# A change to a kernel

A Trainium2 kernel in raw Bass. Each change is traced through the code before it is run; then its result is given, and at the end why.

## The inputs

The reference program's inputs, by name, type and shape:

~~~text
x: float32 [1, 256, 256]
ctx_768: float32 [1, 4096, 192]
mask_1x1xSxS2_bk0: bool [1, 1, 256, 4096]
L0_xattn_ln_gamma: float32 [256]
L0_xattn_ln_beta: float32 [256]
L0_xattn_Wq: float32 [256, 1024]
L0_xattn_Wkv: float32 [192, 2048]
L0_xattn_Wo: float32 [1024, 256]
L0_xattn_bo: float32 [256]
L0_attn_Wqkv_w: float32 [768, 256]
L0_attn_Wqkv_b: float32 [768]
L0_attn_proj: float32 [24, 16]
L0_attn_out_w: float32 [256, 256]
L0_attn_out_b: float32 [256]
L0_ffn_w_q: float32 [2048, 256]
L0_ffn_keys: float32 [8, 64, 2, 128]
L0_ffn_expert_down: float32 [4096, 256]
L0_ffn_expert_up: float32 [4096, 256]
L0_ffn_norm_w: float32 [256]
L1_xattn_Wq: float32 [256, 256]
L1_xattn_bq: float32 [256]
L1_xattn_Wk: float32 [192, 256]
L1_xattn_bk: float32 [256]
L1_xattn_Wv: float32 [192, 256]
L1_xattn_bv: float32 [256]
L1_attn_wq: float32 [256, 256]
L1_attn_bq: float32 [256]
L1_attn_wk: float32 [256, 256]
L1_attn_bk: float32 [256]
L1_attn_wv: float32 [256, 256]
L1_attn_bv: float32 [256]
L1_attn_wo: float32 [256, 256]
L1_attn_bo: float32 [256]
L1_ffn_W_gate_router: float32 [256, 8]
L1_ffn_expert_bias: float32 [8]
L1_ffn_Wg: float32 [8, 256, 192]
L1_ffn_Wu: float32 [8, 256, 192]
L1_ffn_Wd: float32 [8, 192, 256]
L1_ffn_Wg_s: float32 [256, 192]
L1_ffn_Wu_s: float32 [256, 192]
L1_ffn_Wd_s: float32 [192, 256]
~~~

## The kernel

This version passes the check below. Parts that the changes do not touch are left out, as marked.

~~~python
from contextlib import ExitStack
import numpy as np
import concourse.bass as bass
from concourse import mybir
ACT = mybir.ActivationFunctionType
ALU = mybir.AluOpType
AX = mybir.AxisListType
F32 = mybir.dt.float32
BF16 = mybir.dt.bfloat16
U32 = mybir.dt.uint32
I32 = mybir.dt.int32
U8 = mybir.dt.uint8
P = 128
T = 256
TT = T // P
D = 256
DC = D // P
CD = 192
S2 = 4096
BLK = 512
NBLK = S2 // BLK
KT_PER = BLK // P
XH, XD = 16, 64
XP = XH // 2
MASKED = -1e30
LH, LM = 16, 24
EXPERTS = 4096
# ... lines 28 to 33 stand in the diff
REM = FF - P
MOE_ORDER = (0, 1, 9, 2, 3, 10, 4, 5, 11, 6, 7, 12, 13, 8)
RING = (3, 4, 5, 6)
ACCS = ((0, 1), (7, 2))
UNITS = 2 * S2 // 1024
COLUMNS = ["L0_xattn_ln_gamma", "L0_xattn_ln_beta", "L0_ffn_norm_w", "L1_xattn_bq", "L1_attn_bq", "L1_attn_bk"]
EPS, RMS_EPS = 1e-5, 1e-6
SCALE_AND_EPS = [(1 + EPS, EPS * EPS), (1.0, EPS), (1 + RMS_EPS, EPS * RMS_EPS), (1.0, EPS), (1.0, EPS), (1.0, EPS)]
ROWS = ["L0_xattn_bo", "L0_attn_v_b", "L0_attn_out_b", "L1_attn_bv", "L1_attn_bo"]
class Chain:
    def __init__(self, eng, sem):
        self.eng, self.sem, self.n = eng, sem, 0
    def __call__(self, ins):
        self.n += 1
        ins.then_inc(self.sem, 1)
        self.eng.wait_ge(self.sem, self.n)
def build(nc, a, out):
    with ExitStack() as ctx:
        def sb(name, shape, dt=F32):
# ... lines 53 to 59 stand in the diff
        x_res = sb("x_res", [P, TT, D])
        xn = sb("xn", [P, TT, D])
        xnT = sb("xnT", [P, DC, T])
        bn = sb("bn", [P, TT, 6])
        mv = sb("mv", [P, TT, 2])
        rstd = sb("rstd", [P, TT])
        var = sb("var", [P, TT])
        root = sb("root", [P, TT])
        newton = sb("newton", [P, TT])
        columns = sb("columns", [P, len(COLUMNS) * DC])
        rows = sb("rows", [P, len(ROWS) * D])
        def column(name, c):
            k = COLUMNS.index(name) * DC + c
            return columns[:, k:k + 1]
        def row(name):
            k = ROWS.index(name) * D
            return rows[:, k:k + D].unsqueeze(1).to_broadcast([P, TT, D])
        region_a = sb("region_a", [P, 14336])
        region_g = sb("region_g", [P, 8192])
        keys = region_a[:, 0:4096].rearrange("p (m n) -> p m n", m=XP)
# ... lines 80 to 82 left out
        o_acc = region_g[:, 0:2048].rearrange("p (m n) -> p m n", m=XP)
        prob = region_g[:, 2048:4096].rearrange("p (b e k) -> p b e k", b=2, e=2)
        mask_w = region_g[:, 6144:8192]
        oT = region_g[:, 2048:4096].rearrange("p (c n) -> p c n", c=8)
# ... lines 87 to 103 left out
        def part(region, at, size):
            return region[:, at:at + size]
        q2T = part(region_a, 0, 1024).rearrange("p (c n) -> p c n", c=4)
        k2T = part(region_a, 1024, 1024).rearrange("p (c n) -> p c n", c=4)
        q2sq = part(region_a, 2048, 1024).rearrange("p (c n) -> p c n", c=4)
        k2sq = part(region_a, 3072, 1024).rearrange("p (c n) -> p c n", c=4)
        fq = part(region_a, 4096, 1024).rearrange("p (t h m) -> p t h m", t=TT, h=LH)
        fk = part(region_a, 5120, 1024).rearrange("p (t h m) -> p t h m", t=TT, h=LH)
        fqT = part(region_a, 6144, 1024).rearrange("p (c n) -> p c n", c=4)
        fkT = part(region_a, 7168, 1024).rearrange("p (c n) -> p c n", c=4)
        p2 = part(region_a, 8192, 4096).rearrange("p (b g t k) -> p b g t k", b=2, g=4, t=TT)
        p2T = [part(region_a, at, 2048).rearrange("p (g k) -> p g k", g=4) for at in (12288, 2048)]
        mixed = part(region_g, 0, 3072).rearrange("p (b g n) -> p b g n", b=2, g=4)
        v2 = part(region_g, 3072, TT * LH * 32).rearrange("p (t h d) -> p t h d", t=TT, h=LH)
        lin = part(region_g, 4672, TT * D).rearrange("p (t h d) -> p t h d", t=TT, h=LH)
        pvhT = part(region_g, 5184, 2048).rearrange("p (c w n) -> p c w n", c=4, w=2)
        att = part(region_g, 4160, TT * D).rearrange("p (t h d) -> p t h d", t=TT, h=LH)
        att_flat = part(region_g, 4160, TT * D).rearrange("p (t n) -> p t n", t=TT)
        attT = sb("attT", [P, DC, T])
        w_q3 = part(region_d, 0, 4096).rearrange("p (g d) -> p g d", g=2 * EH)
        keysT = part(region_u, 4224, 1024)
        downT = region_d[:, :].rearrange("p (c e) -> p c e", c=DC)
# ... lines 126 to 131 stand in the diff
        iota_h = part(region_a, 6400, GS * P // 2).bitcast(BF16).rearrange("p (l s) -> p l s", s=GS)
        chosen_h = part(region_a, 7424, 5 * P // 2).bitcast(BF16).rearrange("p (k n) -> p k n", k=5)
        rest_w = part(region_a, 7744, P)
        iota = part(region_a, 5120, P)
        chosenT = part(region_a, 5248, 3 * P).rearrange("p (s n) -> p s n", s=3)
        top = part(region_a, 5632, TT * 2 * EH * 8).rearrange("p (t g k) -> p t g k", t=TT, g=2 * EH)
        top_i = part(region_a, 5888, TT * 2 * EH * 8).bitcast(U32).rearrange("p (t g k) -> p t g k", t=TT, g=2 * EH)
        top_f = part(region_a, 6144, TT * 2 * EH * 8).rearrange("p (t g k) -> p t g k", t=TT, g=2 * EH)
        pairs = part(region_a, 0, TT * EH * 64).rearrange("p (t h k) -> p t h k", t=TT, h=EH)
        pick = part(region_a, 1024, 512).rearrange("p (k j) -> p k j", j=8)
        best = part(region_a, 2048, P).rearrange("p (t k) -> p t k", t=TT)
        best_i = part(region_a, 2176, P).bitcast(U32).rearrange("p (t k) -> p t k", t=TT)
        rank_i = part(region_a, 2304, 2 * P).bitcast(U32).rearrange("p (s t k) -> p s t k", s=2, t=TT)
        rank = part(region_a, 2560, 2 * P).rearrange("p (s t k) -> p s t k", s=2, t=TT)
        side = part(region_a, 2816, 2 * P).rearrange("p (s t k) -> p s t k", s=2, t=TT)
# ... lines 147 to 153 stand in the diff
        wv4b = part(qT_flat, 1154, D)[0:CD - P + 1]
        ctxT_a = region_d[:, 0:S2]
        ctxT_b = region_d[:, S2:2 * S2]
        ctx_rows = part(region_a, 8192, S2 // P * CD).rearrange("p (k d) -> p k d", k=S2 // P)
        q4T = part(region_g, 0, 512).rearrange("p (c n) -> p c n", c=DC)
        qk_a = part(region_g, 512, T)
        qk_b = part(region_g, 768, P)
        p4 = part(region_g, 1024, 2048).rearrange("p (b k) -> p b k", b=2)
        p4T = part(region_g, 3072, 2048).rearrange("p (b k) -> p b k", b=2)
        o4 = part(region_g, 5120, TT * CD).rearrange("p (t d) -> p t d", t=TT)
        o4T_a = part(region_g, 5504, T)
        o4T_b = part(region_g, 5760, T)[0:CD - P + 1]
        nm4_half = sb("nm4_half", [P, TT, 2])
        nm4_run = sb("nm4_run", [P, TT])
        q_bk4 = sb("q_bk4", [P, TT])
        shift4 = sb("shift4", [P, TT])
        nm4_new = sb("nm4_new", [P, TT])
        diff4 = sb("diff4", [P, UNITS])
        alpha4 = sb("alpha4", [P, UNITS])
# ... lines 173 to 175 left out
        q5T = part(region_g, 0, 512).rearrange("p (c n) -> p c n", c=DC)
        k5T = part(region_g, 512, 512).rearrange("p (c n) -> p c n", c=DC)
        v5 = part(region_g, 1024, 512).rearrange("p (t n) -> p t n", t=TT)
        s5 = part(region_g, 1536, 512).rearrange("p (t n) -> p t n", t=TT)
        p5 = part(region_g, 2048, 512).rearrange("p (t n) -> p t n", t=TT)
        p5T = part(region_g, 2560, 512)
        keep5 = part(region_g, 6016, 512).rearrange("p (t n) -> p t n", t=TT)
        fill5 = part(region_g, 6528, 512).rearrange("p (t n) -> p t n", t=TT)
# ... lines 184 to 189 left out
        silu6 = part(region_g, 4096, 4 * T).rearrange("p (b n) -> p b n", b=4)
        h6 = part(region_g, 512, FT * T).rearrange("p (m n) -> p m n", m=FT)
# ... lines 192 to 257 left out
        sim_psum, down_psum, gelu_ready, chosen_ready, chosenT_psum = (
            sem(n) for n in ("sim_psum", "down_psum", "gelu_ready", "chosen_ready", "chosenT_psum"))
        hit_ready, hot_ready, mixw_psum, hidden_ready = (
            sem(n) for n in ("hit_ready", "hot_ready", "mixw_psum", "hidden_ready"))
# ... lines 262 to 274 left out
        def refine_rstd(dve, step):
            step(nc.vector.reciprocal(rstd[:, :], root[:, :]))
            step(nc.vector.scalar_tensor_tensor(newton[:, :], var[:, :], -0.5, rstd[:, :], ALU.mult, ALU.mult))
            step(nc.vector.tensor_tensor(newton[:, :], newton[:, :], rstd[:, :], ALU.mult))
            step(nc.vector.scalar_tensor_tensor(rstd[:, :], newton[:, :], 1.5, rstd[:, :], ALU.add, ALU.mult))
# ... lines 280 to 282 left out
        def layer_norm(dve, step, src, dst, after):
# ... lines 284 to 289 left out
            nc.vector.tensor_scalar(var[:, :], mv[:, :, 1], *SCALE_AND_EPS[norms[0]], ALU.mult, ALU.add).then_inc(var_ready, 1)
# ... lines 291 to 293 left out
            for t in range(TT):
                ins = nc.vector.tensor_scalar(dst[:, t], src(t), mv[:, t, 0:1], rstd[:, t:t + 1],
                                              ALU.subtract, ALU.mult)
                ins.then_inc(after, 1)
        def within(b, last):
            return nc.s_assert_within(b, 0, last)
        def kept(t):
            return x_res[:, t]
        def summed(banks):
            return lambda t: bank[banks[t]][:, 0:D]
        def add_residual(banks):
            for t in range(TT):
                nc.tensor.matmul(bank[banks[t]][:, 0:D], lhsT=ident[:, :], rhs=x_res[:, t, :], start=True, stop=False)
        def turn_xn(pe, nth, into, spare=0, spare_bank=7):
            for k in range(spare):
                nc.tensor.transpose(bank[spare_bank][:, k % 4 * P:(k % 4 + 1) * P], ident[:, :], ident[:, :])
            for t in range(TT):
                pe.wait_ge(xn_ready, TT * (nth - 1) + t + 1)
                for c in range(DC):
                    mm = nc.tensor.transpose(into[c][:, t * P:(t + 1) * P],
                                             xn[:, t, c * P:(c + 1) * P], ident[:, :])
                    if t == TT - 1:
                        mm.then_inc(xnT_psum, 1)
        def turn_and_project(pe, nth, src, banks, w, into):
            add_residual(into)
            pe.wait_ge(att_ready, nth)
            for c in range(DC):
                for t in range(TT):
                    mm = nc.tensor.transpose(bank[banks[c]][:, t * P:(t + 1) * P], src[:, t, c * P:(c + 1) * P],
                                             ident[:, :])
# ... lines 324 to 335 left out
        def keep_first(act, nth, banks):
            act.wait_ge(xn_ready, TT * nth - 1)
            nc.scalar.copy(x_res[:, 0], bank[banks[0]][:, 0:D]).then_inc(x_ready, 1)
        def keep_second(banks):
            nc.vector.tensor_copy(x_res[:, 1], bank[banks[1]][:, 0:D]).then_inc(x_ready, 1)
        block = ctx.enter_context(nc.Block())
        @block.sync
        def _(sp):
            sp.dma_start(x_res[:, :, :], a["x"].rearrange("(t p) d -> p t d", p=P)).then_inc(x_in, 16)
            sp.dma_start(ident[:, :], a["ident"]).then_inc(ident_in, 16)
# ... lines 346 to 351 left out
            for k in range(2):
                own, cols = slice(64 * k, 64 * k + 64), slice(1024 * k, 1024 * k + 1024)
                sp.dma_start(wkv[own, 1, cols], a["Wkv"][P:CD, cols]).then_inc(wkv_in, 16)
            sp.wait_ge(range_set, 1)
            first = sp.value_load(rng_i[0:1, 0:1], min_val=0, max_val=NBLK - 1)
            def load_block(b):
                sp.dma_start(ctx_a[:, :], a["ctxT"][0:P, bass.ds(b * BLK, BLK)]).then_inc(ctx_landed, 16)
                for k in range(2):
                    sp.dma_start(ctx_b[64 * k:64 * k + 64, :], a["ctxT"][P:CD, bass.ds(b * BLK, BLK)]
# ... lines 361 to 365 left out
            with sp.Fori(0, n_blocks) as i:
# ... lines 367 to 381 left out
            for c in range(2):
                sp.dma_start(up[:, c * 16:(c + 1) * 16], a["up"].rearrange("(h l) d -> l h d", l=P)[:, c * 16:(c + 1) * 16]
# ... lines 384 to 388 left out
            sp.dma_start(ctx_rows, a["ctx"].rearrange("(k p) d -> p k d", p=P)).then_inc(ctx_rows_in, 16)
            sp.wait_ge(down_psum, ET // 2)
# ... lines 391 to 411 left out
        def _(pe):
# ... lines 413 to 415 left out
            for k in range(14):
                nc.tensor.transpose(bank[3][:, k % 4 * P:(k % 4 + 1) * P], ident[:, :], ident[:, :])
# ... lines 418 to 431 left out
            def keys_and_values(p):
                own, s = slice(p * P, (p + 1) * P), slot_of("kv", p)
                half, k = p // KT_PER, p % KT_PER
                cols = slice(1024 + half * 512, 1024 + half * 512 + 512)
                tile = slice(k * P, (k + 1) * P)
                nc.tensor.matmul(bank[2 * s][:, :], lhsT=wkv[:, 0, own], rhs=ctx_a[:, :], start=True, stop=False)
                nc.tensor.matmul(bank[2 * s + 1][:, :], lhsT=ctx_a[:, tile], rhs=wkv[:, 0, cols],
                                 start=True, stop=False)
                nc.tensor.matmul(bank[2 * s][:, :], lhsT=wkv[0:64, 1, own], rhs=ctx_b[0:64, :],
# ... lines 441 to 449 left out
            def turn(p, t, base16, base32):
                u = 2 * p + t
                for e in range(2):
                    pe.wait_ge(prob_ready, base32 + (2 * u + e + 3))
                    pe.wait_ge((pT_even, pT_odd)[e], base16 + (u + 3))
                    for k in range(KT_PER):
                        mm = nc.tensor.transpose(bank[4 + e][:, k * P:(k + 1) * P],
                                                 prob[:, u % 2, e, k * P:(k + 1) * P], ident[:, :])
                    mm.then_inc(pT_psum, 1)
            def values(p, base8, base16):
# ... lines 460 to 462 left out
                for t in range(TT):
                    nc.tensor.transpose(into[:, T + t * P:T + (t + 1) * P],
                                        alpha[:, m, t].rearrange("p e d -> p (e d)"), ident[:, :])
# ... lines 466 to 475 left out
            with pe.Fori(0, n_blocks) as i:
                base8 = pe.snap(i * 8)
                base16 = pe.snap(i * 16)
                base32 = pe.snap(i * 32)
                base48 = pe.snap(i * 48)
                def scores(p, t):
# ... lines 482 to 490 left out
                    for e in range(2):
                        own = slice(64 * e, 64 * e + 64)
                        mm = nc.tensor.matmul(bank[2 * s + e][:, :], lhsT=qT[own, p, t * P:(t + 1) * P],
                                              rhs=keys[own, p, :], start=True, stop=True)
# ... lines 495 to 514 left out
            for t in range(TT):
                mm = nc.tensor.transpose(bank[0][:, t * P:(t + 1) * P], l_rep[:, t].rearrange("p g k -> p (g k)"),
                                         ident[:, :])
# ... lines 518 to 522 left out
            for j in range(2):
                for g in range(4):
                    own = slice(32 * g, 32 * g + 32)
                    mm = nc.tensor.matmul(bank[g][:, j * T:(j + 1) * T], lhsT=pick_pair[own, j, :], rhs=l_T[own, :],
# ... lines 527 to 563 left out
            def scores2(c):
# ... lines 565 to 568 left out
                for t in range(TT):
                    for g in range(4):
                        mm = nc.tensor.matmul(bank[4 + g][:, t * T:(t + 1) * T],
                                              lhsT=of_head(q2T, g, c, slice(t * P, (t + 1) * P)),
                                              rhs=of_head(k2T, g, c, slice(0, T)), start=True, stop=True)
# ... lines 574 to 589 left out
            def turn2(c, g):
# ... lines 591 to 594 left out
                for j in range(TT):
                    for t in range(TT):
                        mm = nc.tensor.transpose(bank[g % 2][:, (2 * j + t) * P:(2 * j + t + 1) * P],
                                                 p2[:, c % 2, g, t, j * P:(j + 1) * P], ident[:, :])
# ... lines 599 to 601 left out
            def values2(c):
# ... lines 603 to 606 left out
                for j in range(TT):
                    for g in range(4):
                        mm = nc.tensor.matmul(head_rows(c, g, slice(0, T)), lhsT=v2[:, j, 4 * c + g, :],
                                              rhs=p2T[c % 2][:, g, j * T:(j + 1) * T], start=j == 0, stop=j == TT - 1)
                mm.then_inc(pv2_psum, 1)
            def products(c):
# ... lines 613 to 616 left out
                for j, cols in ((0, slice(0, T)), (1, slice(P, T))):
                    for g in range(4):
                        mm = nc.tensor.matmul(bank[4 + g][:, j * T:j * T + T - j * P],
                                              lhsT=of_head(fkT, g, c, slice(j * P, (j + 1) * P)),
# ... lines 621 to 623 left out
            def mixed_values(c):
                pe.wait_ge(mix_ready, 4 * (c + 1))
                for g in range(4):
                    nc.tensor.matmul(head_rows(c, g, slice(T, 2 * T)), lhsT=v2[:, 0, 4 * c + g, :],
                                     rhs=mixed[:, c % 2, g, 0:T], start=True, stop=False)
                for g in range(4):
                    mm = nc.tensor.matmul(head_rows(c, g, slice(T + P, 2 * T)), lhsT=v2[:, 1, 4 * c + g, :],
                                          rhs=mixed[:, c % 2, g, T:T + P], start=False, stop=True)
                mm.then_inc(hv_psum, 1)
            def turn_features(f, first):
                for c in range(4):
                    for t in range(TT):
                        mm = nc.tensor.transpose(bank[first + c // 2][:, (c % 2) * T + t * P:(c % 2) * T + (t + 1) * P],
                                                 f[:, t, 4 * c:4 * c + 4, :].rearrange("p h m -> p (h m)"), ident[:, :])
                    if c % 2:
                        mm.then_inc(fT_psum, 1)
            def turn_back(c):
                pe.wait_ge(pvhT_ready, c + 1)
                for w in range(2):
                    for t in range(TT):
                        dst = bank[4 + 2 * w + t][:, c * P:(c + 1) * P] if c < 3 else bank[w][:, t * P:(t + 1) * P]
                        mm = nc.tensor.transpose(dst, pvhT[:, c, w, t * P:(t + 1) * P], ident[:, :])
# ... lines 646 to 680 left out
            for k in range(10):
                nc.tensor.transpose(bank[2][:, k % 4 * P:(k % 4 + 1) * P], ident[:, :], ident[:, :])
# ... lines 683 to 686 left out
            pe.wait_ge(x_ready, 3)
            for t in range(TT):
                for half in range(2):
                    for c in range(DC):
                        mm = nc.tensor.matmul(bank[2 + 2 * t + half][:, :], lhsT=xnT[:, c, t * P:(t + 1) * P],
                                              rhs=w_sim[:, c, half * 512:(half + 1) * 512],
                                              start=c == 0, stop=c == DC - 1)
                    mm.then_inc(sim_psum, 1)
            pe.wait_ge(experts_in, 32)
            for e in range(ET):
                b = e // 2
                if e % 2 == 0 and b >= 4:
                    pe.wait_ge(gelu_ready, b - 3)
                for c in range(DC):
                    mm = nc.tensor.matmul(bank[(6, 7, 0, 1)[b % 4]][:, (e % 2) * T:(e % 2 + 1) * T],
                                          lhsT=downT[:, c, e * P:(e + 1) * P], rhs=xnT[:, c, :],
                                          start=c == 0, stop=c == DC - 1)
                if e % 2:
                    mm.then_inc(down_psum, 1)
# ... lines 706 to 736 stand in the diff
            pe.wait_ge(xnT_ready, 8)
            pe.wait_ge(x_ready, 5)
            for m in range(DC):
                for c in range(DC):
                    mm = nc.tensor.matmul(bank[2][:, m * T:(m + 1) * T], lhsT=wq4[:, c, m * P:(m + 1) * P],
                                          rhs=xnT[:, c, :], start=c == 0, stop=c == DC - 1)
            mm.then_inc(q4_psum, 1)
            pe.wait_ge(q4_ready, 2)
            for c in range(DC):
                mm = nc.tensor.matmul(bank[3][:, 0:T], lhsT=wk4T[:, c, 0:P], rhs=q4T[:, c, :],
                                      start=c == 0, stop=c == DC - 1)
            mm.then_inc(qk4_psum, 1)
            for c in range(DC):
                for t in range(TT):
                    mm = nc.tensor.matmul(bank[4][64 * t:64 * t + 64, 0:P], lhsT=wk4T[:, c, P:CD],
                                          rhs=q4T[:, c, t * P:(t + 1) * P], start=c == 0, stop=c == DC - 1)
            mm.then_inc(qk4_psum, 1)
            for t in range(TT):
                for c in range(DC):
# ... lines 756 to 762 left out
            def keys4(i, half):
                return slice(i * 1024 + half * 512, i * 1024 + half * 512 + 512)
# ... lines 765 to 770 left out
            def scores4_b(i, half, t):
                own = slice(64 * t, 64 * t + 64)
                return nc.tensor.matmul(bank[2 * t + half][:, :], lhsT=qk_b[own, :], rhs=ctxT_b[own, keys4(i, half)],
                                        start=False, stop=True)
            def turn4(u):
                for half in range(2):
# ... lines 777 to 779 left out
                    for k in range(4):
                        mm = nc.tensor.transpose(bank[4 + half][:, k * P:(k + 1) * P],
                                                 p4[:, u % 2, half * 512 + k * P:half * 512 + (k + 1) * P], ident[:, :])
# ... lines 783 to 813 left out
            for t in range(TT):
                mm = nc.tensor.transpose(bank[0][:, t * P:(t + 1) * P], o4[:, t, 0:P], ident[:, :])
            mm.then_inc(o4T_psum, 1)
            for t in range(TT):
                mm = nc.tensor.transpose(bank[1][0:CD - P, t * P:(t + 1) * P], o4[:, t, P:CD], ident[:, :])
# ... lines 819 to 847 left out
            for t in range(TT):
                pe.wait_ge(p5_ready, t + 1)
                for j in range(TT):
                    mm = nc.tensor.transpose(bank[0][:, (2 * t + j) * P:(2 * t + j + 1) * P], p5[:, t, j * P:(j + 1) * P],
                                             ident[:, :])
# ... lines 853 to 873 left out
            def gate_and_up(n):
# ... lines 875 to 878 left out
                for w, at in ((wg6, 0), (wu6, T)):
                    for c in range(DC):
                        mm = nc.tensor.matmul(bank[b][0:size, at:at + T], lhsT=w[:, c, m * P:m * P + size],
                                              rhs=xnT[:, c, :], start=c == 0, stop=c == DC - 1)
                mm.then_inc(up6_psum, 1)
            def down_pair(j):
# ... lines 885 to 889 left out
                for t in range(TT):
                    tokens, into = slice(t * P, (t + 1) * P), slice(t * D, (t + 1) * D)
# ... lines 892 to 894 left out
                    for k in range(2):
                        own = slice(REM * k, REM * k + REM)
                        mm = nc.tensor.matmul(bank[ACCS[j % 2][k]][:, into], lhsT=h6[own, 9 + j, tokens],
                                              rhs=wd6[own, 9 + j, :], start=False, stop=True)
# ... lines 899 to 913 left out
        def _(act):
# ... lines 915 to 932 left out
            with act.Fori(0, n_blocks) as i:
                base8 = act.snap(i * 8)
                base16 = act.snap(i * 16)
                base32 = act.snap(i * 32)
# ... lines 937 to 939 left out
                def exps(p, t):
# ... lines 941 to 949 left out
                    nc.scalar.activation(alpha[:, p, t], m_diff[:, p, t, :].unsqueeze(2).to_broadcast([P, 2, XD]), ACT.Exp
# ... lines 951 to 992 left out
            def exps2(c, g):
                h = 4 * c + g
                act.wait_ge(s2_ready, h + 1)
                for t in range(TT):
                    own = p2[:, c % 2, g, t, :]
                    ins = nc.scalar.activation(own, own, ACT.Exp, scale=-1.0, bias=nm2[:, t, h:h + 1],
# ... lines 999 to 1040 left out
            for b in range(ET // 2):
                act.wait_ge(down_psum, b + 1)
                nc.scalar.activation(hidden[:, 2 * b:2 * b + 2, :],
# ... lines 1044 to 1106 left out
        def _(dve):
# ... lines 1108 to 1123 left out
            def find_range():
# ... lines 1125 to 1129 left out
                step(nc.vector.tensor_tensor(ends.rearrange("p (k b) -> p k b", k=2),
                                             counted.unsqueeze(1).to_broadcast([1, 2, NBLK]),
                                             blk_ends[:, :].rearrange("p (k b) -> p k b", k=2), ALU.mult))
# ... lines 1133 to 1135 left out
                step(nc.vector.tensor_scalar(rng[:, 3 * NBLK + 4:3 * NBLK + 5], minus_n, -1.0, 1.0, ALU.mult, ALU.max))
# ... lines 1137 to 1143 left out
            step(nc.vector.tensor_tensor(is_row[:, :], is_row[:, :], any_q[:, :], ALU.mult))
# ... lines 1145 to 1149 left out
            def add_sums(p, base8, base16):
                m, nth = p % XP, base8 + (p + 3)
                dve.wait_ge(alpha_ready, base16 + (2 * p + 6))
                nc.vector.tensor_tensor(l_run[:, m], l_run[:, m], alpha[:, m, :, :, 0], ALU.mult).then_inc(l_scaled, 1)
                dve.wait_ge(l_scaled, nth)
                nc.vector.tensor_tensor(l_run[:, m], l_run[:, m], l_blk[:, m], ALU.add).then_inc(l_added, 1)
            def add_values(p, base8):
                m, nth, turned = p % XP, base8 + (p + 3), bank[6 + p % 2]
                dve.wait_ge(o_psum, nth)
                nc.vector.tensor_tensor(o_acc[:, m, :], o_acc[:, m, :], turned[:, T:2 * T], ALU.mult
                                        ).then_inc(o_scaled, 1)
                dve.wait_ge(o_scaled, nth)
                nc.vector.tensor_tensor(o_acc[:, m, :], o_acc[:, m, :], turned[:, 0:T], ALU.add).then_inc(o_added, 1)
            with dve.Fori(0, n_blocks) as i:
                base8 = dve.snap(i * 8)
                base16 = dve.snap(i * 16)
                base32 = dve.snap(i * 32)
                at = within(first + i, NBLK - 1) * BLK
                nc.vector.tensor_scalar(bias_h[:, :, :], mask_b[:, :, bass.ds(at, BLK)], -1.0, -MASKED,
                                        ALU.add, ALU.mult).then_inc(bias_ready, 1)
# ... lines 1170 to 1211 left out
            for t in range(TT):
                ins = nc.vector.tensor_scalar(l_rep[:, t, :, 0:2 * XP].rearrange("p g (m e) -> p g m e", m=XP),
                                              l_run[:, :, t, :].unsqueeze(1).to_broadcast([P, 4, XP, 2]),
                                              is_row[:, t:t + 1], None, ALU.mult)
# ... lines 1216 to 1218 left out
            def scale_output(p):
                dve.wait_ge(recip_psum, 1)
                nc.vector.tensor_tensor(oT[:, p, :], o_acc[:, p, :], bank[p % 4][:, p // 4 * T:(p // 4 + 1) * T], ALU.mult
# ... lines 1222 to 1241 left out
            step(nc.vector.tensor_scalar(qk_bias[:, 0:8], qk_bias[:, 0:8], 0.5, None, ALU.mult))
            dve.wait_ge(xnT_psum, 4)
            nc.vector.tensor_copy(xnT[:, 1, :], bank[1][:, 0:T]).then_inc(xnT_ready, 1)
            for m in range(4):
                dve.wait_ge(qk2_psum, 1 + m // 2)
                nc.vector.tensor_scalar(q2T[:, m, :], bank[2 + m // 2][:, (m % 2) * T:(m % 2 + 1) * T], 0.5,
                                        qk_bias[:, m:m + 1], ALU.mult, ALU.add).then_inc(q2_ready, 1)
            dve.wait_ge(q2_ready, 4)
            nc.vector.tensor_tensor(q2sq, q2T, q2T, ALU.mult).then_inc(q2_ready, 1)
# ... lines 1251 to 1272 left out
            def mix(c):
                if c >= 2:
                    dve.wait_ge(hv_psum, c - 1)
                for g in range(4):
                    dve.wait_ge(mix_psum, 4 * c + g + 1)
                    nc.vector.tensor_tensor(mixed[:, c % 2, g, :], bank[4 + g][:, 0:T + P], mixT, ALU.mult
# ... lines 1279 to 1281 left out
            for t in range(TT):
                dve.wait_ge(fq_psum, t + 1)
                step(nc.vector.tensor_reduce(q_ls[:, t, :], features(2 + t), AX.X, ALU.max))
                nc.vector.tensor_tensor(fq[:, t, :, 0:LM], features(2 + t),
                                        q_ls[:, t, :].unsqueeze(2).to_broadcast([P, LH, LM]), ALU.subtract
# ... lines 1287 to 1293 left out
            for t in range(TT):
                nc.vector.tensor_tensor(fk[:, t, :, 0:LM], features(t),
                                        k_stab[:, :].unsqueeze(2).to_broadcast([P, LH, LM]), ALU.subtract
# ... lines 1297 to 1317 left out
            nc.vector.tensor_tensor(stat[:, 1], stat[:, 1], sum2[:, :, :], ALU.mult)
# ... lines 1319 to 1323 left out
            def normalise(parts):
                for own, local, glob in parts:
                    nc.vector.tensor_tensor(att[own], local[..., 0:16], spread(3, own), ALU.mult)
                for own, local, glob in parts:
                    ins = nc.vector.tensor_scalar(stat[:, 2][own], glob[..., 16], 1e-24, None, ALU.max)
                step(ins)
                for own, local, glob in parts:
                    ins = nc.vector.tensor_tensor(stat[:, 2][own], stat[:, 2][own], stat[:, 1][own], ALU.add)
                step(ins)
                for own, local, glob in parts:
                    ins = nc.vector.reciprocal(stat[:, 2][own], stat[:, 2][own])
                step(ins)
                for own, local, glob in parts:
                    ins = nc.vector.tensor_tensor(lin[own], glob[..., 0:16], spread(2, own), ALU.mult)
                step(ins)
                for own, local, glob in parts:
                    ins = nc.vector.tensor_tensor(att[own], att[own], lin[own], ALU.add)
                return ins
            def spread(k, own):
                x = stat[:, k][own]
                return x.unsqueeze(len(x.shape)).to_broadcast([*x.shape, 16])
            dve.wait_ge(turned_psum, 3)
            normalise([((slice(None), t, slice(0, 12)), head(4 + t, 12), head(6 + t, 12)) for t in range(TT)])
            dve.wait_ge(turned_psum, 4)
            ins = normalise([((slice(None), slice(None), slice(12, LH)), both(0), both(1))])
# ... lines 1349 to 1355 left out
            nc.vector.tensor_scalar(xnT[:, 1, :], bank[1][:, 0:T], column("L0_ffn_norm_w", 1), None, ALU.mult
                                    ).then_inc(xnT_ready, 1)
            dve.wait_ge(iota_in, 16)
            nc.vector.tensor_copy(iota_h, iota.unsqueeze(2).to_broadcast([P, P, GS]))
# ... lines 1360 to 1362 left out
                    sims = [bank[2 + 2 * t + half][:, k * NK:(k + 1) * NK] for k in range(EH)]
                    for k in range(EH):
                        ins = nc.vector.max(top[:, t, half * EH + k, :], sims[k])
                    step(ins)
                    for k in range(EH):
                        ins = nc.vector.max_index(top_i[:, t, half * EH + k, :], top[:, t, half * EH + k, :], sims[k])
            step(ins)
            nc.vector.tensor_copy(top_f, top_i)
            sided = top.rearrange("p t (h s) k -> p t h s k", s=2)
            for t in range(TT):
                ins = nc.vector.tensor_tensor(pairs[:, t].rearrange("p h (a b) -> p h a b", a=8),
                                              sided[:, t, :, 0, :].unsqueeze(3).to_broadcast([P, EH, 8, 8]),
                                              sided[:, t, :, 1, :].unsqueeze(2).to_broadcast([P, EH, 8, 8]), ALU.add)
            step(ins)
            for t in range(TT):
                for h in range(EH):
                    ins = nc.vector.max(best[:, t, h * 8:(h + 1) * 8], pairs[:, t, h, :])
            step(ins)
            for t in range(TT):
                for h in range(EH):
# ... lines 1383 to 1389 stand in the diff
            step(nc.vector.tensor_copy(rank, rank_i))
            for k in range(2):
                for t in range(TT):
                    step(nc.vector.tensor_tensor(pick, rank[:, k, t, :].unsqueeze(2).to_broadcast([P, 64, 8]),
                                                 iota[:, 0:8].unsqueeze(1).to_broadcast([P, 64, 8]), ALU.is_equal))
                    keys = top_f[:, t].rearrange("p (h s) k -> p h s k", s=2)[:, :, k, :]
                    picked = pick.rearrange("p (h k) j -> p h k j", h=EH)
                    step(nc.vector.tensor_tensor(picked, picked, keys.unsqueeze(2).to_broadcast([P, EH, 8, 8]),
                                                 ALU.mult))
                    step(nc.vector.tensor_reduce(side[:, k, t, :], pick, AX.X, ALU.add))
            step(nc.vector.scalar_tensor_tensor(expert, side[:, 0], float(NK), side[:, 1], ALU.mult, ALU.add))
            step(nc.vector.tensor_copy(expert_i, expert))
# ... lines 1402 to 1411 stand in the diff
            step(nc.vector.tensor_copy(chosen_h[:, 2], chosenT[:, 2]))
            step(nc.vector.tensor_tensor(rest_w, chosenT[:, 2], chosen_h[:, 2], ALU.subtract))
            step(nc.vector.tensor_copy(chosen_h[:, 3], rest_w))
            step(nc.vector.tensor_tensor(chosen_h[:, 4], rest_w, chosen_h[:, 3], ALU.subtract))
            def one_hots(g, n, at):
                def over(k, size):
                    return chosen_h[:, k, bass.ds(at, GS)].unsqueeze(1).to_broadcast([P, size, GS])
# ... lines 1419 to 1445 stand in the diff
            nc.vector.memset(o4T_b[CD - P:CD - P + 1], 1.0).then_inc(ones4_set, 1)
            nc.vector.memset(nm4_run[:, :], 3e38)
            nc.vector.memset(l4[:, :], 0.0)
            step(nc.vector.memset(o4, 0.0))
            dve.wait_ge(xnT_psum, 8)
            nc.vector.tensor_copy(xnT[:, 1, :], bank[1][:, 0:T]).then_inc(xnT_ready, 1)
            dve.wait_ge(q4_psum, 1)
            for m in range(DC):
                nc.vector.tensor_scalar(q4T[:, m, :], bank[2][:, m * T:(m + 1) * T], column("L1_xattn_bq", m), None,
                                        ALU.add).then_inc(q4_ready, 1)
            dve.wait_ge(qk4_psum, 2)
            nc.vector.tensor_copy(qk_b, bank[4][:, 0:P]).then_inc(qk4_ready, 1)
            dve.wait_ge(qk4_psum, 3)
            step(nc.vector.tensor_copy(q_bk4[:, :], bank[5][:, 0:TT]))
            def maxima4(u):
                t = u % TT
                dve.wait_ge(s4_psum, u + 1)
                for half in range(2):
                    ins = nc.vector.tensor_reduce(nm4_half[:, t, half:half + 1], bank[2 * (u % 2) + half][:, :], AX.X,
# ... lines 1465 to 1480 left out
            def add_values4(u):
# ... lines 1482 to 1484 left out
                nc.vector.scalar_tensor_tensor(o4[:, t, :], o4[:, t, :], alpha4[:, u:u + 1], bank[6 + u % 2][:, 0:CD],
                                               ALU.mult, ALU.add).then_inc(o4_added, 1)
            def add_sums4(u):
                t = u % TT
                dve.wait_ge(alpha4_ready, u + 1)
                step(nc.vector.scalar_tensor_tensor(l4[:, t:t + 1], l4[:, t:t + 1], alpha4[:, u:u + 1],
                                                    sum4[:, u, 0:1], ALU.mult, ALU.add))
# ... lines 1492 to 1507 left out
            for t in range(TT):
                nc.vector.tensor_scalar(o4[:, t, :], o4[:, t, :], l4[:, t:t + 1], None, ALU.mult).then_inc(o4_normed, 1)
# ... lines 1510 to 1517 left out
            for m in range(DC):
                nc.vector.tensor_scalar(q5T[:, m, :], bank[3][:, m * T:(m + 1) * T], column("L1_attn_bq", m),
                                        D ** -0.5, ALU.add, ALU.mult).then_inc(qkv5_ready, 1)
# ... lines 1521 to 1524 left out
            for t in range(TT):
                dve.wait_ge(s5_psum, t + 1)
                step(nc.vector.tensor_tensor(s5[:, t], bank[6 + t][:, 0:T], keep5[:, t], ALU.mult))
# ... lines 1528 to 1534 left out
            for t in range(TT):
                ins = nc.vector.tensor_scalar(att_flat[:, t], bank[1][:, t * D:(t + 1) * D], l4[:, t:t + 1], None, ALU.mult)
# ... lines 1537 to 1549 left out
            step(nc.vector.tensor_tensor(biased, score, ebias6.unsqueeze(1).to_broadcast([P, TT, MOE]), ALU.add))
# ... lines 1551 to 1564 left out
            step(nc.vector.tensor_tensor(chosen1, chosen1, score, ALU.mult))
# ... lines 1566 to 1568 left out
            for t in range(TT):
                ins = nc.vector.tensor_scalar(weight[:, t], chosen1[:, t], r6_s[:, t:t + 1], None, ALU.mult)
            step(ins)
            def gated(n):
# ... lines 1573 to 1575 left out
                nc.vector.tensor_tensor(h6[0:size, m, :], bank[RING[n % 4]][0:size, T:2 * T], silu6[0:size, n % 4, :],
                                        ALU.mult).then_inc(h6_ready, 1)
            def add_pair(j):
                dve.wait_ge(down6_psum, j + 1)
                for t in range(TT):
                    ins = nc.vector.scalar_tensor_tensor(x_res[:, t], bank[ACCS[j % 2][0]][:, t * D:(t + 1) * D],
                                                         weight[:, t, 2 * j:2 * j + 1], x_res[:, t],
                                                         ALU.mult, ALU.add)
                step(ins)
                for t in range(TT):
                    ins = nc.vector.scalar_tensor_tensor(x_res[:, t], bank[ACCS[j % 2][1]][:, t * D:(t + 1) * D],
                                                         weight[:, t, 2 * j + 1:2 * j + 2], x_res[:, t],
                                                         ALU.mult, ALU.add)
# ... lines 1589 to 1599 left out
        def _(pool):
# ... lines 1601 to 1605 left out
            nc.gpsimd.partition_all_reduce(k_stab[:, :], k_max[:, :], P, bass.bass_isa.ReduceOp.max
# ... lines 1607 to 1611 left out
def laid_out(i):
# ... lines 1613 to 1625 left out
    a = {
# ... lines 1627 to 1636 left out
        "downT": np.ascontiguousarray(f["L0_ffn_expert_down"].T), "up": f["L0_ffn_expert_up"],
        "ctx": f["ctx_768"][0], "wq4": f["L1_xattn_Wq"],
# ... lines 1639 to 1650 left out
        "ident": np.eye(P, dtype=np.float32),
# ... lines 1652 to 1668 left out
~~~

## The check

Each version is built for the chip and then run in the instruction-level simulator with its race detector on. The run must end, and the outputs must be finite and agree with the reference within bounds. A version can fail by a data race, a semaphore race, a deadlock, NaN or inf, wrong values, a read of memory that it has not written, or a refusal by the build. The simulator fills memory that was never written with NaN and refuses most reads of bytes that still belong to an earlier tile.

## Change 1, to the kernel above

~~~diff
--- before.py
+++ after.py
@@ -28,6 +28,8 @@
 ET = EXPERTS // P
 EH, NK = 8, 64
 GS = 16
+HALF = P // GS // 2
+BESIDE = 7
 FF, MOE = 192, 8
 FALL = (MOE + 1) * FF
 FT = (FALL + P - 1) // P
@@ -53,7 +55,8 @@
             return ctx.enter_context(nc.sbuf_tensor(name, shape, dt))
         def sem(name):
             return ctx.enter_context(nc.semaphore(name))
-        bank = [ctx.enter_context(nc.psum_tensor(f"bank{i}", [P, 512], F32)) for i in range(8)]
+        banks = ctx.enter_context(nc.psum_tensor("bank", [P, 8, 512], F32))
+        bank = [banks[:, i, :] for i in range(8)]
         ident = sb("ident", [P, P])
         turns = sb("turns", [P, XH])
         ones = sb("ones", [P, P])
@@ -126,6 +129,7 @@
         up = region_u[:, :].rearrange("p (h d) -> p h d", h=ET)
         w_sim = sb("w_sim", [P, DC, 2 * EH * NK])
         hidden = region_g[:, :].rearrange("p (h t) -> p h t", h=ET)
+        hidden_sh = region_g[:, :].rearrange("p (h t s n) -> p t s h n", h=ET, t=TT, s=2)
         hot_lo = part(region_a, 0, GS * P).bitcast(BF16).rearrange("p (b l s) -> p b l s", b=2, s=GS)
         hot_hi = part(region_a, 2048, 3 * GS * ET).bitcast(BF16).rearrange("p (b w h s) -> p b w h s", b=2, w=3, s=GS)
         hit_hi = part(region_a, 4096, GS * ET).bitcast(BF16).rearrange("p (b h s) -> p b h s", b=2, s=GS)
@@ -147,7 +151,7 @@
         expert = part(region_a, 3072, P).rearrange("p (t k) -> p t k", t=TT)
         expert_i = part(region_a, 3200, P).bitcast(U32).rearrange("p (t k) -> p t k", t=TT)
         split_i = part(region_a, 3328, 2 * P).bitcast(U32).rearrange("p (s t k) -> p s t k", s=2, t=TT)
-        chosen = part(region_a, 3584, 3 * P).rearrange("p (s n) -> p s n", s=3)
+        chosen = part(region_a, 3584, 6 * P).rearrange("p (s t c n) -> p s t c n", s=3, t=TT, c=2)
         wq4 = part(qT_flat, 0, 512).rearrange("p (c n) -> p c n", c=DC)
         wk4T = part(qT_flat, 512, 2 * (CD + 1)).rearrange("p (c n) -> p c n", c=DC)
         wv4a = part(qT_flat, 898, D)
@@ -706,31 +710,47 @@
                 if e == ET - 7:
                     pe.wait_ge(chosen_ready, 3)
                     for k in range(3):
-                        mm = nc.tensor.transpose(bank[2][:, k * P:(k + 1) * P], chosen[:, k, :], ident[:, :])
+                        for t in range(TT):
+                            mm = nc.tensor.transpose(bank[2 + t][:, k * P:(k + 1) * P],
+                                                     chosen[:, k, t].rearrange("p c n -> p (c n)"), ident[:, :])
                     mm.then_inc(chosenT_psum, 1)
             pe.wait_ge(gelu_ready, ET // 2 - 2)
             add_residual((6, 7))
-            with pe.Fori(0, P // GS // 2) as i:
+            def up_rows(t, e, last):
+                return nc.tensor.matmul(bank[6 + t][:, 0:D], lhsT=hidden[:, e, t * P:(t + 1) * P],
+                                        rhs=up[:, e, :], start=False, stop=last)
+            def mix_weights(g, n, each):
+                pe.wait_ge(hot_ready, n)
+                pe.wait_ge(hidden_ready, n)
+                for s in range(GS):
+                    for w in range(3):
+                        for k in range(2):
+                            own = slice(64 * k, 64 * k + 64)
+                            mm = nc.tensor.matmul(
+                                bank[2 + 2 * g + k][:, :].rearrange("p (h s) -> p h s", h=ET)[:, :, s],
+                                lhsT=hot_lo[own, g, :, s], rhs=hot_hi[own, g, w, :, s], start=w == 0, stop=w == 2)
+                            if s == GS - 1 and w == 2:
+                                mm.then_inc(mixw_psum, 1)
+                    each(s)
+            def nothing(s):
+                pass
+            with pe.Fori(0, HALF // 2) as i:
                 two = pe.snap(i * 2)
                 for g in range(2):
-                    pe.wait_ge(hot_ready, two + (g + 1))
-                    pe.wait_ge(hidden_ready, two + (g + 1))
-                    for s in range(GS):
-                        for w in range(3):
-                            for t in range(TT):
-                                own = slice(64 * t, 64 * t + 64)
-                                mm = nc.tensor.matmul(
-                                    bank[2 + 2 * g + t][:, :].rearrange("p (h s) -> p h s", h=ET)[:, :, s],
-                                    lhsT=hot_lo[own, g, :, s], rhs=hot_hi[own, g, w, :, s], start=w == 0, stop=w == 2)
-                                if s == GS - 1 and w == 2:
-                                    mm.then_inc(mixw_psum, 1)
+                    mix_weights(g, two + (g + 1), nothing)
             pe.wait_ge(gelu_ready, ET // 2)
-            pe.wait_ge(hidden_ready, 2 + P // GS)
+            pe.wait_ge(hidden_ready, 2 + HALF)
             pe.wait_ge(up_in, 32)
-            for t in range(TT):
-                for e in range(ET):
-                    mm = nc.tensor.matmul(bank[6 + t][:, 0:D], lhsT=hidden[:, e, t * P:(t + 1) * P],
-                                          rhs=up[:, e, :], start=False, stop=e == ET - 1)
+            for q in range(HALF):
+                def one_of_first_half(s):
+                    if s % 2 == 1 and s // 2 < BESIDE:
+                        up_rows(0, q * BESIDE + s // 2, False)
+                mix_weights(q % 2, HALF + q + 1, one_of_first_half)
+            for e in range(HALF * BESIDE, ET):
+                up_rows(0, e, e == ET - 1)
+            pe.wait_ge(hidden_ready, 2 + 2 * HALF)
+            for e in range(ET):
+                mm = up_rows(1, e, e == ET - 1)
             mm.then_inc(y_psum, 1)
             turn_xn(pe, 4, (bank[0], bank[1]), spare=26, spare_bank=5)
             pe.wait_ge(late_w_in, 128)
@@ -1383,7 +1403,7 @@
                     ins = nc.vector.max_index(best_i[:, t, h * 8:(h + 1) * 8], best[:, t, h * 8:(h + 1) * 8],
                                               pairs[:, t, h, :])
             step(ins)
-            nc.vector.tensor_scalar(chosen[:, 2, :], best.rearrange("p t k -> p (t k)"), 0.0, None, ALU.max
+            nc.vector.tensor_scalar(chosen[:, 2], best.unsqueeze(2).to_broadcast([P, TT, 2, 64]), 0.0, None, ALU.max
                                     ).then_inc(chosen_ready, 1)
             nc.vector.tensor_scalar(rank_i[:, 0], best_i, 3, None, ALU.logical_shift_right)
             step(nc.vector.tensor_scalar(rank_i[:, 1], best_i, 7, None, ALU.bitwise_and))
@@ -1402,10 +1422,14 @@
             nc.vector.tensor_scalar(split_i[:, 0], expert_i, P - 1, None, ALU.bitwise_and)
             step(nc.vector.tensor_scalar(split_i[:, 1], expert_i, 7, None, ALU.logical_shift_right))
             for k in range(2):
-                nc.vector.tensor_copy(chosen[:, k, :], split_i[:, k].rearrange("p t k -> p (t k)")
+                nc.vector.tensor_copy(chosen[:, k], split_i[:, k].unsqueeze(2).to_broadcast([P, TT, 2, 64])
                                       ).then_inc(chosen_ready, 1)
             dve.wait_ge(chosenT_psum, 1)
-            step(nc.vector.tensor_copy(chosenT, bank[2][:, 0:3 * P].rearrange("p (s n) -> p s n", s=3)))
+            for k in range(2):
+                own = slice(64 * k, 64 * k + 64)
+                turned = banks[own, 2:4, 0:3 * P].rearrange("p t (s c n) -> p s t c n", s=3, c=2)[:, :, :, k, :]
+                ins = nc.vector.tensor_copy(chosenT[own].rearrange("p s (t n) -> p s t n", t=TT), turned)
+            step(ins)
             for k in range(2):
                 nc.vector.memset(stat[:, k, 0, 1:2], 0.0).then_inc(hidden_ready, 1)
             nc.vector.tensor_copy(chosen_h[:, 0:2], chosenT[:, 0:2])
@@ -1419,27 +1443,22 @@
                 nc.vector.tensor_tensor(hit_hi[:, g], iota_h[:, 0:ET], over(1, ET), ALU.is_equal).then_inc(hit_ready, 1)
                 nc.vector.tensor_tensor(hot_lo[:, g], iota_h, over(0, P), ALU.is_equal)
                 dve.wait_ge(hit_ready, n)
-                for w in range(3):
-                    ins = nc.vector.tensor_tensor(hot_hi[:, g, w], hit_hi[:, g], over(2 + w, ET), ALU.mult)
-                ins.then_inc(hot_ready, 1)
-            def weigh(g, n, at):
-                dve.wait_ge(mixw_psum, n + n)
-                for t in range(TT):
-                    own = hidden[:, :, bass.ds(at + t * P, GS)]
-                    ins = nc.vector.tensor_tensor(own, bank[2 + 2 * g + t][:, :].rearrange("p (h s) -> p h s", h=ET),
-                                                  own, ALU.mult)
-                ins.then_inc(hidden_ready, 1)
+                nc.vector.tensor_tensor(hot_hi[:, g], hit_hi[:, g].unsqueeze(1).to_broadcast([P, 3, ET, GS]),
+                                        chosen_h[:, 2:5, bass.ds(at, GS)].unsqueeze(2).to_broadcast([P, 3, ET, GS]),
+                                        ALU.mult).then_inc(hot_ready, 1)
+            def weigh(n):
+                dve.wait_ge(mixw_psum, 2 * n + 2)
+                t, at, b = n // HALF, n % HALF * GS, 2 + 2 * (n % 2)
+                own = hidden_sh[:, t, :, :, at:at + GS]
+                nc.vector.tensor_tensor(own, banks[:, b:b + 2, :].rearrange("p k (h s) -> p k h s", h=ET),
+                                        own, ALU.mult).then_inc(hidden_ready, 1)
             one_hots(0, 1, 0)
+            one_hots(1, 2, GS)
             dve.wait_ge(gelu_ready, ET // 2)
-            with dve.Fori(0, P // GS // 2 - 1) as i:
-                two, at = dve.snap(i * 2), dve.snap(i * (2 * GS))
-                one_hots(1, two + 2, at + GS)
-                weigh(0, two + 1, at)
-                one_hots(0, two + 3, at + 2 * GS)
-                weigh(1, two + 2, at + GS)
-            one_hots(1, P // GS, P - GS)
-            weigh(0, P // GS - 1, P - 2 * GS)
-            weigh(1, P // GS, P - GS)
+            for n in range(2 * HALF):
+                weigh(n)
+                if n + 2 < 2 * HALF:
+                    one_hots(n % 2, n + 3, (n + 2) * GS)
             dve.wait_ge(y_psum, 3)
             layer_norm(dve, step, summed((6, 7)), xn, after=xn_ready)
             keep_second((6, 7))
~~~

### Trace

1. The diff in order.
- Constants: `HALF = P // GS // 2` = 4, `BESIDE` = 7; ET = 32.
- PSUM: eight tensors become one `[P, 8, 512]`; `bank[i]` becomes a view of it.
- `hidden_sh`: a new view of region_g. `chosen` grows from 384 to 768 columns at region_a 3584.
- PE: six transposes into banks 2 and 3; `up_rows`, `mix_weights` on banks 2 to 5; a two-trip Fori, then four unrolled mixes with bank 6 accumulation between; waits on hot_ready, hidden_ready, gelu_ready, up_in.
- DVE: `chosen` written twice over, `chosenT` gathered from banks 2 and 3, one three-part `hot_hi` product, `weigh(n)` over two banks, the Fori unrolled.

2. PSUM tensor. 8 x 512 x 4 B = 16 KiB per partition, the whole of PSUM, as before. `banks[:, i, :]` starts at 2 KiB multiples, so each `bank[i]` is still one bank. Every printed use slices `bank[i][...]`, as is done to other views such as `prob`. Nothing changes for a matmul's one-bank limit.

3. Does the longer `chosen` hit something live? It covers 3584..4352. `hot_hi` is 2 x 3 x 32 x 16 bf16 = 1536 words, 2048..3584, and ends where `chosen` starts. `hit_hi` is 4096..4608 and overlaps `chosen[:, 2]` at 4096..4352. `hit_hi` is written only inside `one_hots`, after `dve.wait_ge(chosenT_psum, 1)`, and that increment sits on the last transpose reading `chosen`. PE matmuls complete in program order, per the Trainium skill's TensorE page, so all six reads are done. `iota` at 5120 and `top` at 5632 are clear.

4. Layout. `best.unsqueeze(2)` is [P, 2, 1, 64], broadcast to [P, 2, 2, 64], matching `chosen[:, 2]`. `split_i[:, k].unsqueeze(2)` matches likewise. A transpose of `chosen[:, s, t]` puts slot n on partitions n and 64+n of bank 2+t, with token 0..127 in column s*128+token. The old version had tile t's slots on partition half t instead.
- The gather: `banks[own, 2:4, 0:384]` splits into (s=3, c=2, n=64), and index c = k keeps token half k on partition half k. The result is p, s, t, n, three free dimensions, written into chosenT column t*64+n. So column 64t+n on half k stands for token 128t+64k+n.
- All 128 partitions and 384 columns of chosenT are written, and `step(ins)` closes both copies before `chosen_h` reads them.

5. Do banks 2 and 3 hold live data at the transposes? The sims there were read by `max` and `max_index`, stepped before any chosen_ready increment; PE waits for chosen_ready 3. The later mix in those banks waits on hot_ready 1, after the gather's step. Down matmuls meanwhile use 6, 7, 0, 1.

6. `weigh`. n = 0: t 0, at 0, banks 2, 3. n = 3: t 0, at 48, banks 4, 5. n = 4: t 1, at 0, banks 2, 3. n = 7: t 1, at 48, banks 4, 5. `own` is p, s(2, step 64), h(32, step 256), 16: tokens 128t+at.. and 128t+64+at... Bank b+k, laid (h s), carries half k of contraction, hence token half k: the two orders agree. `one_hots` column at = 16n is 64t + at%64, agreeing with step 4. The operands have three free dimensions, one PSUM input, fp32; reading several PSUM banks with one instruction is allowed by the advanced-details page of the Trainium skill.

7. `hot_hi` in one instruction: hit_hi [3 (step 0), 32, 16], chosen_h[:, 2:5] [3, 32 (step 0), 16], output contiguous. Values equal the former three products; `dve.wait_ge(hit_ready, n)` precedes it. hot_lo is earlier on the same strict FIFO engine, so the hot_ready increment also covers it.

8. Buffer reuse by counts. Mix n (from 1) waits hot_ready n and hidden_ready n. Two memsets give 2; weigh number j (from 1) makes 2+j, so hidden_ready n means weigh n-2 has finished with the same bank pair. mixw_psum gains 2 per mix; `weigh(n)` waits 2n+2, which is mix n+1 wholly done. Only then does `one_hots(n % 2, n + 3, ...)` rewrite that half: n = 0 rewrites half 0 for the third mix, n = 5 rewrites half 1 for the eighth with at = 112. PE reads halves by g: Fori gives n = 1, 2, 3, 4 on 0, 1, 0, 1; the unrolled part n = 5..8 on 0, 1, 0, 1.

9. Does the earlier `one_hots(1, 2, GS)` destroy anything? hot_lo half 1 is 1024..2048 and hot_hi half 1 is 2816..3584: `pick`, `side`, `expert`, `expert_i`, `split_i`. Their readers are DVE instructions covered by later steps. It moved ahead of the gelu wait, yet it touches region_a only; `hidden` lies in region_g.

10. Could PE and DVE lock? PE waits hidden_ready 6 before mix 5. weigh(3) needs mixw_psum 8, made by mix 4, already issued; hot sets 3 and 4 follow weigh(0) and weigh(1). Set 5 follows weigh(2). Then weigh(4) waits 10 from mix 5. For mix 8, set 8 follows weigh(5), which needs mix 6. Final wait 10 = 2 + 8 weighs. The order advances.

11. Does bank 6 read unfinished `hidden`? `up_rows(0, ...)` reads tokens 0..127; weighs 0..3 cover at 0, 16, 32, 48 in both halves, and hidden_ready 6 gates them. Weighs 4..7 write tokens 128..255, disjoint bytes. Tile 1 is read after hidden_ready 10. gelu_ready 16 and up_in 32 stand before the first row.

12. Rows: s = 1, 3, ..., 13 gives seven per mix; q = 0: 0..6, q = 3: 21..27; then 28..31, stop at 31. Each e appears once. `start=True` in the mix clears bits of banks 2 to 5 only; bank 6 keeps the residual's. The k = 0 and k = 1 row tiles target different banks, so the row-tile collision rule on the PSUM page of the Trainium skill is respected. The old end-of-chain increment on y_psum stays single.

13. After the end: spare transposes in bank 5 come after hidden_ready 10, so weigh(7) has read it. Banks 0 and 1 were released at gelu_ready 16.

14. Forecast: no fault is met. The riskiest new access is PE reading tile 0 of `hidden` while DVE still rewrites tile 1; `pe.wait_ge(hidden_ready, 2 + HALF)` and the disjoint token ranges close it. Residual doubt lies in how the build takes one eight-bank PSUM tensor and the four-dimensional views.

Verdict before the run: it passes the check (chance of passing: 88 in 100).

### Result

The version passed the check.

## Why change 1 passed

A near version failed with a data race:

~~~text
PsumBankConflict: PSUM bank conflict (core 0): PE WRITE(bank) and the earlier PE WRITE(bank) both use PSUM bank 2, partitions 0-31, and nothing orders them: the earlier instruction is PE instruction #1057 and engine PE is only synchronized with PE instructions through #1040. PSUM collision: two Tensor Engine matmuls from different row tiles (stationary operands at SBUF partitions 0 and 64, tiling mode 64x128) write the same PSUM bank quadrant (partitions 0-63 and 0-63) without ordering. The PE array runs different row tiles of one tiling mode concurrently; on trn2 this is NRT error 1004 (PSUM_COLLISION) at 4 or more fp32 columns per matmul and silently wrong sums at 1-2 columns.
[cut]
~~~

From that version to this one:

~~~diff
--- before.py
+++ after.py
@@ -152,5 +152,5 @@
         expert_i = part(region_a, 3200, P).bitcast(U32).rearrange("p (t k) -> p t k", t=TT)
         split_i = part(region_a, 3328, 2 * P).bitcast(U32).rearrange("p (s t k) -> p s t k", s=2, t=TT)
-        chosen = part(region_a, 3584, 3 * P).rearrange("p (s n) -> p s n", s=3)
+        chosen = part(region_a, 3584, 6 * P).rearrange("p (s t c n) -> p s t c n", s=3, t=TT, c=2)
         wq4 = part(qT_flat, 0, 512).rearrange("p (c n) -> p c n", c=DC)
         wk4T = part(qT_flat, 512, 2 * (CD + 1)).rearrange("p (c n) -> p c n", c=DC)
@@ -712,8 +712,6 @@
                     for k in range(3):
                         for t in range(TT):
-                            for s in range(2):
-                                own = slice(64 * s, 64 * s + 64)
-                                mm = nc.tensor.transpose(bank[2][0:64, k * P + 64 * t:k * P + 64 * t + 64],
-                                                         chosen[own, k, 64 * t:64 * t + 64], ident[own, own])
+                            mm = nc.tensor.transpose(bank[2 + t][:, k * P:(k + 1) * P],
+                                                     chosen[:, k, t].rearrange("p c n -> p (c n)"), ident[:, :])
                     mm.then_inc(chosenT_psum, 1)
             pe.wait_ge(gelu_ready, ET // 2 - 2)
@@ -1406,5 +1404,5 @@
                                               pairs[:, t, h, :])
             step(ins)
-            nc.vector.tensor_scalar(chosen[:, 2, :], best.rearrange("p t k -> p (t k)"), 0.0, None, ALU.max
+            nc.vector.tensor_scalar(chosen[:, 2], best.unsqueeze(2).to_broadcast([P, TT, 2, 64]), 0.0, None, ALU.max
                                     ).then_inc(chosen_ready, 1)
             nc.vector.tensor_scalar(rank_i[:, 0], best_i, 3, None, ALU.logical_shift_right)
@@ -1425,8 +1423,12 @@
             step(nc.vector.tensor_scalar(split_i[:, 1], expert_i, 7, None, ALU.logical_shift_right))
             for k in range(2):
-                nc.vector.tensor_copy(chosen[:, k, :], split_i[:, k].rearrange("p t k -> p (t k)")
+                nc.vector.tensor_copy(chosen[:, k], split_i[:, k].unsqueeze(2).to_broadcast([P, TT, 2, 64])
                                       ).then_inc(chosen_ready, 1)
             dve.wait_ge(chosenT_psum, 1)
-            step(nc.vector.tensor_copy(chosenT, bank[2][:, 0:3 * P].rearrange("p (s n) -> p s n", s=3)))
+            for k in range(2):
+                own = slice(64 * k, 64 * k + 64)
+                turned = banks[own, 2:4, 0:3 * P].rearrange("p t (s c n) -> p s t c n", s=3, c=2)[:, :, :, k, :]
+                ins = nc.vector.tensor_copy(chosenT[own].rearrange("p s (t n) -> p s t n", t=TT), turned)
+            step(ins)
             for k in range(2):
                 nc.vector.memset(stat[:, k, 0, 1:2], 0.0).then_inc(hidden_ready, 1)
~~~

The place that breaks most easily is the turn of `chosen`. Slots must end up on both partition halves while the two 64-token halves are handled apart. The line that keeps it right is `chosen[:, k, t].rearrange("p c n -> p (c n)"), ident[:, :]`. It turns all 128 rows in one transpose into `bank[2 + t][:, k * P:(k + 1) * P]`, so no 64-row tiles arise. The doubled layout `c=2` supplies slots on both halves, and the two gather copies select the token half.

The near version sliced `chosen[own, ...]` and `ident[own, own]`, with `own` at partitions 0 and 64. Both went to `bank[2][0:64, ...]`. Its message names stationary operands at 0 and 64, mode 64x128, bank 2, partitions 0-63 twice. The pair is two of those transposes: the mix matmuls write 128 partitions, and the version whose diff takes these 64-row transposes out passed.

The deciding rule is in the message and on the PSUM page of the Trainium skill: different row tiles of one tiling mode may not write one bank quadrant unordered. PE program order does not close this. Both `s` also named the same destination columns, so one token half would have overwritten the other (not run).

The mix keeps its 64-row operands apart with `bank[2 + 2 * g + k]`.

On a chip. No chip run of this version is shown, and a pass in the simulator leaves that open.

The trace in hindsight. The forecast was right. Step 4 carries it: the full-width transposes and the gather put token 128t+64k+n on half k. Step 12 states the row-tile rule but tests it on the mix only; it was not asked of the transposes, where the near version failed, though 128-row operands leave no row tiles there. Recounted: `hot_hi` ends at 3584, `chosen` covers 3584..4352, mix 5 waits for 6, the last wait is 10, rows 0..27 go beside the mixes and 28..31 after. The result settles step 14's doubt about the eight-bank tensor and the four-dimensional views, in the build and the simulator.

To carry over. When a change splits transposes or matmuls by operand start partition, list the output bank and quadrant of each row tile. Two row tiles of one tiling mode that would write one bank quadrant must be ordered or kept apart, for example by different banks, a semaphore wait or an explicit drain between them, or one full-height operand, since TensorE program order does not separate them.
